# A change to a kernel

A Trainium2 kernel in Tile for eight cores. Each change is traced through the code before it is run; then its result is given, and at the end why.

## The inputs

From the reference program:

~~~python
kernel_name = 'mk_xattn_ffn_d1_seqx_r4_061976'
~~~

The reference program's inputs, by name, type and shape, before any split over the cores:

~~~text
x: bfloat16 [8, 256, 512]
ctx_2048: bfloat16 [8, 256, 512]
L0_xattn_Wq: bfloat16 [512, 512]
L0_xattn_Wk: bfloat16 [128, 512]
L0_xattn_Wv: bfloat16 [128, 512]
L0_xattn_Wfc: bfloat16 [512, 512]
L0_xattn_bfc: bfloat16 [512]
L0_ffn_gate_weight: bfloat16 [8, 512]
L0_ffn_gate_w: bfloat16 [8, 352, 512]
L0_ffn_up_w: bfloat16 [8, 352, 512]
L0_ffn_down_w: bfloat16 [8, 512, 352]
L0_ffn_sh_gate_w: bfloat16 [704, 512]
L0_ffn_sh_up_w: bfloat16 [704, 512]
L0_ffn_sh_down_w: bfloat16 [512, 704]
~~~

## The kernel

This version passes the check below. Lines that stand in the diff are not repeated here, as marked.

~~~python
from contextlib import ExitStack
import concourse.bass as bass
import concourse.tile as tile
from concourse import mybir
from concourse.libnrt import PhysicalAddress, get_dma_mask_from_physical, logical_to_physical_core_id
from concourse.masks import make_identity
from concourse.kernels.custom_comms.operand import DstId, remote_transfer
BF = mybir.dt.bfloat16
F32 = mybir.dt.float32
ALU = mybir.AluOpType
ACT = mybir.ActivationFunctionType
AX = mybir.AxisListType
ENG = mybir.EngineType
GROUPS = [list(range(8))]
ALL = ("core_a", "core_b", "hbm")
P = 128
FC = [(0, 128), (128, 128), (256, 96)]
PIECES = [(0, 1, 4, 0, 2), (1, 4, 8, 0, 1), (2, 4, 8, 1, 2)]
def input_shard_spec():
    return {
        "x": (ALL, None, None),
        "ctx_2048": (ALL, None, None),
        "L0_ffn_gate_w": (ALL, None, None),
        "L0_ffn_up_w": (ALL, None, None),
        "L0_ffn_down_w": (ALL, None, None),
        "L0_ffn_sh_gate_w": (ALL, None),
        "L0_ffn_sh_up_w": (ALL, None),
        "L0_ffn_sh_down_w": (None, ALL),
    }
def _mask(arm, r):
    first = arm.logical - arm.logical % 8
    src, dst = (logical_to_physical_core_id(first + i, arm.node_id_4, trn_type="TRN2") for i in (r, 0))
    return src, dst, get_dma_mask_from_physical(src, dst)
def kernel(tc: tile.TileContext, ins: dict, outs: list) -> None:
    nc = tc.nc
# ... lines 36 to 41 stand in the diff
        sEp = es.enter_context(tc.sbuf_pool(name="sE", bufs=6))
        stage = es.enter_context(tc.sbuf_pool(name="stage", bufs=1))
        st0_cm = tc.sbuf_pool(name="st0", bufs=1)
        st0 = st0_cm.__enter__()
# ... lines 46 to 139 stand in the diff
                else:
                    V.tensor_scalar_mul(o, i, scale)
            elif scale is None:
# ... lines 143 to 152 stand in the diff
        wfcT = big.tile([P, 4, 512], BF, name="wfcT")
        rwT = big.tile([P, 4, 8], BF, name="rwT")
        a_sh = big.tile([P, 8, 1216], BF, name="a_sh")
        a_ex = [big.tile([P, 8, 8 * fn + 512], BF, name=f"a_ex{j}") for j, (f0, fn) in enumerate(FC)]
        QM0 = big.tile([P, 2, 8, 128], BF, name="QM0")
        cc_cm = tc.collective(replica_groups=GROUPS, sems=4,
                              shared_outs=[a_sh[:], a_ex[0][:], a_ex[1][:], a_ex[2][:]])
        cc = cc_cm.__enter__()
        sems = cc.sems
# ... lines 162 to 190 stand in the diff
                if i % 2:
# ... lines 192 to 230 stand in the diff
        xb = mid.tile([P, 2, 512], F32, name="xb")
        x1 = mid.tile([P, 2, 512], F32, name="x1")
        h = mid.tile([P, 2, 512], BF, name="h")
        hT = mid.tile([P, 4, 256], BF, name="hT")
        oh = mid.tile([P, 2, 8, P], BF, name="oh")
        ohT = mid.tile([P, 8, 2, P], BF, name="ohT")
        wg = mid.tile([P, 2, 4, 8], BF, name="wg")
        wg32 = mid.tile([P, 4, 8], F32, name="wg32")
        bfcT = mid.tile([P, 4], BF, name="bfcT")
        L0 = mid.tile([P, 2, 8], F32, name="L0")
        nsg = mid.tile([P, 8], F32, name="nsg")
# ... lines 242 to 272 stand in the diff
            ptv = pt[:, 0:32].rearrange("p (i e) -> p i e", i=4)
# ... lines 274 to 282 stand in the diff
                T.matmul(pt[:, 16:24], onesm[:], rwT[:, k, :], start=(k == 0), stop=(k == 3))
            for t in range(2):
                for k in range(4):
# ... lines 286 to 348 stand in the diff
            T.matmul(rk[:, 0:8], ltri[:], Mb[:, t, :], start=(t == 0), stop=True)
# ... lines 350 to 372 stand in the diff
                sp = psS.tile([P, 4, 128], F32, name="sp")
                T.matmul(sp[:], QM0[:, t, c, :], KB[:, c, :, 0:128], start=True, stop=True)
                V.reduce_max(out=Qaug[:, t, 4 * c:4 * c + 4, 16], in_=sp[:], axis=AX.X)
# ... lines 376 to 382 stand in the diff
                for rr in range(2):
                    for kt in range(2):
                        T.matmul(st[:, rr, kt, :], KB[:, c, 2 * half + rr, kt * 128:(kt + 1) * 128], QM1[i][:, 0, :],
                                 start=True, stop=True)
                E = sEp.tile([P, 2, 2, 128], BF, name="E")
                S.activation(E[:], st[:], ACT.Exp, scale=0.25)
                Es[i, half] = E
            def stD(i, half):
                t, c = divmod(i, 8)
                if c % 4 == 0 and half == 0:
                    ovs[i // 4] = psO.tile([P, 16, 17], F32, name="ov")
                ov = ovs[i // 4]
                E = Es.pop((i, half))
                for rr in range(2):
                    for kt in range(2):
                        T.matmul(ov[:, 4 * (c % 4) + 2 * half + rr, :], E[:, rr, kt, :], V1[:, kt, c, :],
                                 start=(kt == 0), stop=(kt == 1))
# ... lines 400 to 537 stand in the diff
                V.tensor_tensor(out=fin[:, t, :], in0=acc[t][:], in1=x1[:, t, :], op=ALU.add)
        for arm in tc.SwitchCoreId([ENG.Pool]):
            rank = arm.logical % 8
            if rank:
                src_core, dst_core, mask = _mask(arm, rank)
                pa = PhysicalAddress.from_phys(dst_core)
                for i, r0, r1, t0, t1 in PIECES:
                    if r0 <= rank < r1:
                        cc.remote_dma_fused([remote_transfer(
                            dst_ids=[DstId(rid=pa.rid, pnc=pa.pnc)], dma_engine_mask=mask, remote_sem=cc.sems[i].sem,
                            src=fin[:, t0:t1, :], dst=every[:, rank, t0:t1, :])])
            else:
                cc.wait_entry_barrier(synchronizes=[every])
                for i, r0, r1, t0, t1 in PIECES:
                    n_inc = sum(bin(_mask(arm, r)[2]).count("1") for r in range(r0, r1))
                    cc.wait_inc(cc.sems[i], n_inc, acquire=[every[:, r0:r1, t0:t1, :]])
        nc.sync.dma_start(out=out[0].rearrange("(t p) d -> p t d", p=P), in_=fin[:])
        q = 0
        for i, r0, r1, t0, t1 in PIECES:
            for r in range(r0, r1):
                (nc.scalar, nc.sync)[q % 2].dma_start(out=out[r].rearrange("(t p) d -> p t d", p=P)[:, t0:t1], in_=every[:, r, t0:t1, :])
                q += 1
~~~

## The check

Each version is built for the chip and then run in the instruction-level simulator with its race detector on. The run must end, and the outputs must be finite and agree with the reference within bounds. A version can fail by a data race, a semaphore race, a deadlock, NaN or inf, wrong values, a read of memory that it has not written, or a refusal by the build. The simulator fills memory that was never written with NaN and refuses most reads of bytes that still belong to an earlier tile. Tile gives a tile its slot at its first write; tiles of one tag take their slots in the order in which the code first writes them, while other ready work may be reordered; a deadlock over slots is found when the kernel is built.

## Change 1, to the kernel above

~~~diff
--- before.py
+++ after.py
@@ -36,6 +36,7 @@
     out = outs[0]
     x, ctx = ins["x"], ins["ctx_2048"]
     V, S, G, T = nc.vector, nc.scalar, nc.gpsimd, nc.tensor
+    ORDERED = {ENG.PE, ENG.DVE, ENG.Activation}
     with ExitStack() as es:
         big = es.enter_context(tc.sbuf_pool(name="big", bufs=1))
         work = es.enter_context(tc.sbuf_pool(name="work", bufs=2))
@@ -46,94 +47,73 @@
         xs = big.tile([P, 2, 512], BF, name="xs")
         cs = st0.tile([P, 2, 512], BF, name="cs")
         wk = st0.tile([P, 512], BF, name="wk")
-        wv = st0.tile([P, 512], BF, name="wv")
         wq = st0.tile([P, 4, 512], BF, name="wq")
-        wfc = stage.tile([P, 4, 512], BF, name="wfc")
-        gw = stage.tile([P, 3, 512], BF, name="gw")
-        uw = stage.tile([P, 3, 512], BF, name="uw")
-        dw = stage.tile([P, 4, 352], BF, name="dw")
+        rx = big.tile([P, 8192], BF, name="rx")
+        every = rx[:].rearrange("p (r t d) -> p r t d", r=8, t=2)
+        wfc = rx[:, 0:2048].rearrange("p (a d) -> p a d", a=4)
+        gw = rx[:, 2048:3584].rearrange("p (a d) -> p a d", a=3)
+        uw = rx[:, 3584:5120].rearrange("p (a d) -> p a d", a=3)
+        dw = rx[:, 5120:6528].rearrange("p (a d) -> p a d", a=4)
         sg = stage.tile([88, 512], BF, name="sg")
         su = stage.tile([88, 512], BF, name="su")
-        sd = stage.tile([P, 4, 88], BF, name="sd")
+        sd = rx[:, 6528:6880].rearrange("p (a d) -> p a d", a=4)
+        wv = rx[:, 6880:7392]
+        bfcB = rx[:, 7392:7904]
         bfc = stage.tile([1, 512], BF, name="bfc")
-        bfcB = stage.tile([P, 512], BF, name="bfcB")
         rw = stage.tile([8, 512], BF, name="rw")
         wqr = ins["L0_xattn_Wq"].rearrange("(a p) d -> p a d", p=P)
         nc.sync.dma_start(out=xs[:], in_=x[0].rearrange("(t p) d -> p t d", p=P))
+        nc.scalar.dma_start(out=wk[:], in_=ins["L0_xattn_Wk"][:, :])
         nc.scalar.dma_start(out=cs[:], in_=ctx[0].rearrange("(t p) d -> p t d", p=P))
-        nc.scalar.dma_start(out=wk[:], in_=ins["L0_xattn_Wk"][:, :])
         nc.sync.dma_start(out=wq[:, 0:2], in_=wqr[:, 0:2])
         nc.sync.dma_start(out=wq[:, 2:4], in_=wqr[:, 2:4])
-        nc.scalar.dma_start(out=wv[:], in_=ins["L0_xattn_Wv"][:, :])
+        nc.sync.dma_start(out=wv, in_=ins["L0_xattn_Wv"][:, :])
         nc.sync.dma_start(out=sg[:], in_=ins["L0_ffn_sh_gate_w"][:, :])
         nc.sync.dma_start(out=su[:], in_=ins["L0_ffn_sh_up_w"][:, :])
-        nc.sync.dma_start(out=sd[:], in_=ins["L0_ffn_sh_down_w"].rearrange("(a p) f -> p a f", p=P))
-        for wt, nm in ((gw, "L0_ffn_gate_w"), (uw, "L0_ffn_up_w")):
-            nc.sync.dma_start(out=wt[:, 0:2, :], in_=ins[nm][0, 0:256].rearrange("(a p) d -> p a d", p=P))
-        nc.sync.dma_start(out=dw[:], in_=ins["L0_ffn_down_w"][0].rearrange("(a p) f -> p a f", p=P))
-        for wt, nm in ((gw, "L0_ffn_gate_w"), (uw, "L0_ffn_up_w")):
-            nc.sync.dma_start(out=wt[:96, 2, :], in_=ins[nm][0, 256:352])
-        nc.sync.dma_start(out=wfc[:], in_=ins["L0_xattn_Wfc"].rearrange("(a p) d -> p a d", p=P))
+        nc.sync.dma_start(out=sd, in_=ins["L0_ffn_sh_down_w"].rearrange("(a p) f -> p a f", p=P))
+        for wt_, nm in ((gw, "L0_ffn_gate_w"), (uw, "L0_ffn_up_w")):
+            nc.sync.dma_start(out=wt_[:, 0:2, :], in_=ins[nm][0, 0:256].rearrange("(a p) d -> p a d", p=P))
+        nc.sync.dma_start(out=dw, in_=ins["L0_ffn_down_w"][0].rearrange("(a p) f -> p a f", p=P))
+        for wt_, nm in ((gw, "L0_ffn_gate_w"), (uw, "L0_ffn_up_w")):
+            nc.sync.dma_start(out=wt_[:96, 2, :], in_=ins[nm][0, 256:352])
+        nc.sync.dma_start(out=wfc, in_=ins["L0_xattn_Wfc"].rearrange("(a p) d -> p a d", p=P))
+        nc.sync.dma_start(out=rw[:], in_=ins["L0_ffn_gate_weight"][:, :])
         nc.sync.dma_start(out=bfc[:], in_=ins["L0_xattn_bfc"][:].unsqueeze(0))
-        nc.sync.dma_start(out=bfcB[:], in_=ins["L0_xattn_bfc"][:].partition_broadcast(P))
-        nc.sync.dma_start(out=rw[:], in_=ins["L0_ffn_gate_weight"][:, :])
+        nc.sync.dma_start(out=bfcB, in_=ins["L0_xattn_bfc"][:].partition_broadcast(P))
+        dummy = st0.tile([P, 512], BF, name="dummy")
         identt = big.tile([P, P], BF, name="ident")
-        make_identity(nc, identt[:])
         ident = identt[:]
         KB = big.tile([P, 8, 4, 256], BF, name="KB")
-        every = KB[:].rearrange("p a b c -> p (a b c)").rearrange("p (r t d) -> p r t d", r=8, t=2)
         Qaug = big.tile([P, 2, 32, 32], BF, name="Qaug")
         selK = st0.tile([P, 8, 4, 32], BF, name="selK")
         shA = stage.tile([P, 1216], BF, name="shA")
         exA = [stage.tile([P, 8 * fn + 512], BF, name=f"exA{j}") for j, (f0, fn) in enumerate(FC)]
         V1 = big.tile([P, 2, 8, 17], BF, name="V1")
-        nhalf = big.tile([P, 2], F32, name="nhalf")
-        G.memset(selK[:], 0.0)
+        nhalf = big.tile([P, 1], F32, name="nhalf")
+        zero1 = big.tile([P, 1], F32, name="zero1")
+        biasK = big.tile([P, 1], F32, name="biasK")
+        def kb32(c0, c1):
+            return KB[:, c0:c1].rearrange("p a b c -> p (a b c)").bitcast(F32)
+        V.memset(dummy[:], 0.0)
+        V.memset(zero1[:], 0.0)
+        make_identity(nc, ident)
         G.memset(nhalf[:], -0.5)
-        V.memset(KB[:, 0:4], 0.0)
-        V.tensor_copy(selK[:, :, :, 0:16], ident.rearrange("p (c d) -> p c d", c=8).unsqueeze(2).to_broadcast([P, 8, 4, 16]))
-        biasK = big.tile([P, 1], F32, name="biasK")
-        V.tensor_reduce(out=biasK[:], in_=ident.rearrange("p (r s) -> p r s", s=32)[:, :, 16],
-                        op=ALU.add, axis=AX.X, negate=True)
-        G.memset(Qaug[:], 0.0)
+        G.memset(selK[:].rearrange("p a b c -> p (a b c)").bitcast(F32), 0.0)
+        G.memset(Qaug[:].rearrange("p a b c -> p (a b c)").bitcast(F32), 0.0)
         ln = {}
         def ln_stats(src, t, name):
             st = work.tile([P, 6], F32, name=name + "st")
             mv = work.tile([P, 2], F32, name=name + "mv")
             ve = work.tile([P, 1], F32, name=name + "ve")
             rs = work.tile([P, 1], F32, name=name + "rs")
+            ln[name, t] = (mv, rs)
             V.bn_stats(out=st[:], in_=src)
+            yield
             V.bn_aggr(out=mv[:], in_=st[:])
+            yield
             V.tensor_scalar_add(ve[:], mv[:, 1:2], 1e-5)
-            G.tensor_tensor(out=rs[:], in0=ve[:], in1=nhalf[:, 0:1], op=ALU.pow)
-            ln[name, t] = (mv, rs)
-            return mv, rs
-        xn = st0.tile([P, 2, 512], BF, name="xn")
-        for t in range(2):
-            mv, rs = ln_stats(xs[:, t, :], t, "ln1")
-            V.tensor_scalar(xn[:, t, :], xs[:, t, :], mv[:, 0:1], rs[:], ALU.subtract, ALU.mult)
-        V.memset(KB[:, 4:8], 0.0)
-        G.memset(V1[:], 1.0)
-        G.memset(shA[:, 704:1216], 0.0)
-        G.memset(exA[2][:, 768:1280], 0.0)
-        onesm = big.tile([P, P], BF, name="onesm")
-        G.memset(onesm[:], 1.0)
-        ltri = big.tile([P, P], BF, name="ltri")
-        G.memset(ltri[:], 1.0)
-        G.affine_select(out=ltri[:], in_=ltri[:], compare_op=ALU.is_gt, fill=0.0, base=0, pattern=[[1, P]], channel_multiplier=-1)
-        iotai = st0.tile([P, P], mybir.dt.int32, name="iotai")
-        G.iota(iotai[:], [[1, P]], base=0, channel_multiplier=0)
-        iota1 = big.tile([P, P], BF, name="iota1")
-        G.tensor_scalar_add(iota1[:], iotai[:], 1.0)
-        iota8 = big.tile([P, 8], F32, name="iota8")
-        G.tensor_copy(iota8[:], iotai[:, 0:8])
-        gsb = big.tile([P, 2, 8], F32, name="gsb")
-        G.memset(gsb[:], -3e38)
-        ei = [0]
-        def evac(o, i, eng=None, scale=None):
-            if eng is None:
-                eng = ("v", "a")[ei[0] % 2]
-                ei[0] += 1
+            G.tensor_tensor(out=rs[:], in0=ve[:], in1=nhalf[:], op=ALU.pow)
+        def evac(o, i, eng, scale=None):
             if eng == "v":
                 if scale is None:
                     V.tensor_copy(o, i)
@@ -143,10 +123,11 @@
                 S.copy(o, i)
             else:
                 S.mul(o, i, scale)
+        xn = st0.tile([P, 2, 512], BF, name="xn")
         xnT = st0.tile([P, 4, 256], BF, name="xnT")
-        cT = st0.tile([P, 4, 256], BF, name="cT")
+        cT = stage.tile([P, 4, 256], BF, name="cT")
         wkT = st0.tile([P, 4, P], BF, name="wkT")
-        wvT = st0.tile([P, 4, P], BF, name="wvT")
+        wvT = stage.tile([P, 4, P], BF, name="wvT")
         wqT = st0.tile([P, 4, 512], BF, name="wqT")
         kT = st0.tile([P, 256], BF, name="kT")
         Kp = st0.tile([P, 8, 256], BF, name="Kp")
@@ -162,29 +143,61 @@
         def bcast(i, dst, src):
             inc = cc.remote_dma_broadcast_einops(dst, src, remote_sem=sems[i], repeat="R p f -> S p R f")
             cc.wait_inc(sems[i], inc, acquire=[dst])
-        def tr4(pool, src, dst, n_in=P, n_out=P, eng=None, scale=None, name="ptr"):
+        def tr4(pool, src, dst, n_in=P, n_out=P, eng="v", scale=None, name="ptr"):
             pt = pool.tile([P, 4, 128], BF, name=name)
             for k in range(4):
                 T.transpose(pt[:n_out, k, 0:n_in], src(k), identt[:n_in, 0:n_in])
+            yield
             evac(dst, pt[:n_out, :, 0:n_in], eng, scale)
+        def run(g):
+            for _ in g:
+                pass
         def rows(w, *idx):
             return lambda k: w[idx + (slice(k * 128, (k + 1) * 128),)]
-        def qtr(pool, t, c0, n, dst, name="pq", eng="v"):
+        def qtr(pool, t, c0, n, dst, name="pf", eng="v"):
             pt = pool.tile([P, 4, 128], BF, name=name)
             for c in range(n):
                 T.transpose(pt[:, c, :], Qaug[:, t, 4 * (c0 + c):4 * (c0 + c) + 4, :].rearrange("p h s -> p (h s)"), ident)
+            yield
             evac(dst, pt[:, 0:n, :], eng)
-        with tc.psum_pool(name="ps0", bufs=3) as ps0, tc.psum_pool(name="psj", bufs=4) as psj:
-            tr4(ps0, rows(wk, slice(None)), wkT[:])
-            for t in range(2):
-                tr4(ps0, rows(cs, slice(None), t), cT[:, :, t * 128:(t + 1) * 128])
+        with tc.psum_pool(name="ps0", bufs=3) as ps0, tc.psum_pool(name="psj", bufs=4) as psj, \
+                tc.psum_pool(name="psd", bufs=1) as psd, tc.manual_schedule(engines=ORDERED):
+            pd = psd.tile([P, 512], F32, name="pd")
+            for _ in range(7):
+                T.matmul(pd[:], dummy[:, 0:128], dummy[:], start=True, stop=True)
+            V.memset(KB[:, 0:4], 0.0)
+            S.copy(kb32(4, 6), zero1[:].to_broadcast([P, 1024]))
+            g0, g1 = ln_stats(xs[:, 0, :], 0, "ln1"), ln_stats(xs[:, 1, :], 1, "ln1")
+            next(g0), next(g1)
+            tk = tr4(ps0, rows(wk, slice(None)), wkT[:])
+            next(tk)
+            next(g0), next(g1)
+            run(g0)
+            V.tensor_copy(selK[:, :, :, 0:16], ident.rearrange("p (c d) -> p c d", c=8).unsqueeze(2).to_broadcast([P, 8, 4, 16]))
+            run(tk)
+            run(g1)
+            tc0 = tr4(ps0, rows(cs, slice(None), 0), cT[:, :, 0:128], eng="a")
+            tc1 = tr4(ps0, rows(cs, slice(None), 1), cT[:, :, 128:256])
+            next(tc0), next(tc1)
+            run(tc0), run(tc1)
+            V.tensor_reduce(out=biasK[:], in_=ident.rearrange("p (r s) -> p r s", s=32)[:, :, 16],
+                            op=ALU.add, axis=AX.X, negate=True)
+            V.tensor_scalar(xn[:, 0, :], xs[:, 0, :], ln["ln1", 0][0][:, 0:1], ln["ln1", 0][1][:], ALU.subtract, ALU.mult)
+            tq = [tr4(ps0, rows(wq, slice(None), a), wqT[:, :, a * 128:(a + 1) * 128], eng="aava"[a]) for a in range(4)]
+            next(tq[0])
             kps = psj.tile([P, 512], F32, name="pj")
             for k in range(4):
                 T.matmul(kps[:, 0:256], wkT[:, k, :], cT[:, k, :], start=(k == 0), stop=(k == 3))
-            evac(kT[:], kps[:, 0:256], "v")
-            for a in range(2):
-                tr4(ps0, rows(wq, slice(None), a), wqT[:, :, a * 128:(a + 1) * 128])
-            for i in range(4):
+            run(tq[0])
+            V.tensor_copy(kT[:], kps[:, 0:256])
+            next(tq[1])
+            V.tensor_scalar(xn[:, 1, :], xs[:, 1, :], ln["ln1", 1][0][:, 0:1], ln["ln1", 1][1][:], ALU.subtract, ALU.mult)
+            run(tq[1])
+            tx = [tr4(ps0, rows(xn, slice(None), t), xnT[:, :, t * 128:(t + 1) * 128], eng="v") for t in range(2)]
+            next(tx[0])
+            run(tx[0])
+            G.memset(kb32(6, 8), 0.0)
+            def kproj(i):
                 kp2 = psj.tile([P, 2, 256], F32, name="pj")
                 for j in range(2):
                     T.matmul(kp2[:, j, :], selK[:, 2 * i + j, :, :].rearrange("p r s -> p (r s)"), kT[:], start=True, stop=True)
@@ -192,39 +205,43 @@
                     V.tensor_scalar_add(Kp[:, 2 * i:2 * i + 2, :], kp2[:], biasK[:])
                 else:
                     S.activation(Kp[:, 2 * i:2 * i + 2, :], kp2[:], ACT.Identity, bias=biasK[:])
-                if i == 1:
-                    for t in range(2):
-                        tr4(ps0, rows(xn, slice(None), t), xnT[:, :, t * 128:(t + 1) * 128])
+            kproj(0)
+            next(tq[2])
+            kproj(1)
+            next(tq[3])
+            run(tq[3])
+            run(tq[2])
             for r in range(4):
                 sl = slice(32 * r, 32 * r + 32)
                 (S.copy if r == 0 else V.tensor_copy)(KB[sl, 0:4, r, :], Kp[sl, 0:4, :])
-            for a in range(2, 4):
-                tr4(ps0, rows(wq, slice(None), a), wqT[:, :, a * 128:(a + 1) * 128])
-            for t in range(2):
+            next(tx[1])
+            run(tx[1])
+            def qproj(t, eng):
                 qps = psj.tile([P, 512], F32, name="pj")
                 for k in range(4):
                     T.matmul(qps[:], xnT[:, k, t * 128:(t + 1) * 128], wqT[:, k, :], start=(k == 0), stop=(k == 3))
-                evac(Qaug[:, t, :, 0:16], qps[:].rearrange("p (h d) -> p h d", d=16), "av"[t])
-                if t == 0:
-                    qtr(ps0, 0, 0, 4, QM0[:, 0, 0:4, :], name="ptr")
-                    qtr(ps0, 0, 4, 4, QM0[:, 0, 4:8, :], name="ptr", eng="a")
+                evac(Qaug[:, t, :, 0:16], qps[:].rearrange("p (h d) -> p h d", d=16), eng)
+            qproj(0, "a")
+            kproj(2)
+            kproj(3)
+            run(qtr(ps0, 0, 0, 4, QM0[:, 0, 0:4, :], name="ptr"))
+            qproj(1, "a")
+            run(qtr(ps0, 0, 4, 4, QM0[:, 0, 4:8, :], name="ptr"))
             for r in range(4):
                 sl = slice(32 * r, 32 * r + 32)
-                (S.copy if r == 0 else V.tensor_copy)(KB[sl, 4:8, r, :], Kp[sl, 4:8, :])
-            tr4(ps0, rows(wv, slice(None)), wvT[:])
-            for t in range(2):
-                vps = psj.tile([P, 512], F32, name="pj")
-                for k in range(4):
-                    T.matmul(vps[:, 0:128], cT[:, k, t * 128:(t + 1) * 128], wvT[:, k, :], start=(k == 0), stop=(k == 3))
-                evac(V1[:, t, :, 0:16], vps[:, 0:128].rearrange("p (g d) -> p g d", g=8), "a")
-            shv = shA[:, 0:704].rearrange("p (k f) -> p k f", k=4)
-            tr4(ps0, rows(sg, slice(None)), shv[:, :, 0:88], n_in=88, eng="a")
-            tr4(ps0, rows(su, slice(None)), shv[:, :, 88:176], n_in=88, eng="a")
-            tr4(ps0, lambda k: sd[:, k, :], shA[:88, 704:1216].rearrange("p (k f) -> p k f", k=4), n_out=88, eng="a", scale=0.5)
-            bcast(0, a_sh[:], shA[:])
+                (G.tensor_copy if r < 2 else V.tensor_copy)(KB[sl, 4:8, r, :], Kp[sl, 4:8, :])
+        G.memset(V1[:], 1.0)
+        G.memset(shA[:, 704:1216].bitcast(F32), 0.0)
+        G.memset(exA[2][:, 768:1280].bitcast(F32), 0.0)
         st0_cm.__exit__(None, None, None)
         mid = es.enter_context(tc.sbuf_pool(name="mid", bufs=1))
         sA = es.enter_context(tc.sbuf_pool(name="sA", bufs=2))
+        onesm = mid.tile([P, P], BF, name="onesm")
+        ltri = mid.tile([P, P], BF, name="ltri")
+        iotai = mid.tile([P, P], mybir.dt.int32, name="iotai")
+        iota1 = mid.tile([P, P], BF, name="iota1")
+        iota8 = mid.tile([P, 8], F32, name="iota8")
+        gsb = mid.tile([P, 2, 8], F32, name="gsb")
         att = mid.tile([P, 2, 512], BF, name="att")
         attT = mid.tile([P, 4, 256], BF, name="attT")
         xsT = mid.tile([P, 4, 256], BF, name="xsT")
@@ -242,31 +259,51 @@
         wt = mid.tile([P, 2, 8], BF, name="wt")
         Mb = mid.tile([P, 2, 8], BF, name="Mb")
         ws = mid.tile([P, 8], F32, name="ws")
+        cnt = mid.tile([P, 8], mybir.dt.int32, name="cnt")
+        smx = mid.tile([P, 4], F32, name="smx")
         fin = mid.tile([P, 2, 512], BF, name="fin")
-        for t in range(2):
-            G.tensor_tensor(out=xb[:, t, :], in0=xs[:, t, :], in1=bfcB[:], op=ALU.add)
-        fill = []
+        def tables():
+            G.memset(onesm[:], 1.0)
+            G.memset(ltri[:], 1.0)
+            G.affine_select(out=ltri[:], in_=ltri[:], compare_op=ALU.is_gt, fill=0.0, base=0, pattern=[[1, P]], channel_multiplier=-1)
+            G.iota(iotai[:], [[1, P]], base=0, channel_multiplier=0)
+            G.tensor_scalar_add(iota1[:], iotai[:], 1.0)
+            G.tensor_copy(iota8[:], iotai[:, 0:8])
+            G.memset(gsb[:], -3e38)
+            for t in range(2):
+                G.tensor_tensor(out=xb[:, t, :], in0=xs[:, t, :], in1=bfcB, op=ALU.add)
+            G.memset(rx[:, 7904:8192].bitcast(F32), 0.0)
+        def f_v(pool, t):
+            vps = pool.tile([P, 512], F32, name="pf")
+            for k in range(4):
+                T.matmul(vps[:, 0:128], cT[:, k, t * 128:(t + 1) * 128], wvT[:, k, :], start=(k == 0), stop=(k == 3))
+            yield
+            evac(V1[:, t, :, 0:16], vps[:, 0:128].rearrange("p (g d) -> p g d", g=8), "v")
+        shv = shA[:, 0:704].rearrange("p (k f) -> p k f", k=4)
+        def f_sd(pool):
+            yield from tr4(pool, lambda k: sd[:, k, :], shA[:88, 704:1216].rearrange("p (k f) -> p k f", k=4),
+                           n_out=88, eng="a", scale=0.5, name="pf")
+            bcast(0, a_sh[:], shA[:])
+            tables()
+        fills = [lambda p: tr4(p, rows(wv, slice(None)), wvT[:], eng="a", name="pf"),
+                 lambda p: tr4(p, rows(sg, slice(None)), shv[:, :, 0:88], n_in=88, eng="a", name="pf"),
+                 lambda p: tr4(p, rows(su, slice(None)), shv[:, :, 88:176], n_in=88, eng="a", name="pf"),
+                 lambda p: f_v(p, 0), lambda p: f_v(p, 1), f_sd]
+        def f_gate(pool, j, fn, w, off, eng):
+            v = exA[j][:, 0:8 * fn].rearrange("p (k w f) -> p k w f", k=4, w=2)
+            return tr4(pool, lambda k: w[:fn, j, k * 128:(k + 1) * 128], v[:, :, off, :], n_in=fn, eng=eng, name="pf")
+        def f_down(pool, j, f0, fn):
+            yield from tr4(pool, lambda k: dw[:, k, f0:f0 + fn],
+                           exA[j][:fn, 8 * fn:8 * fn + 512].rearrange("p (k f) -> p k f", k=4), n_out=fn, eng="v", scale=0.5, name="pf")
+            bcast(1 + j, a_ex[j][:], exA[j][:])
         for j, (f0, fn) in enumerate(FC):
-            v = exA[j][:, 0:8 * fn].rearrange("p (k w f) -> p k w f", k=4, w=2)
-            def gate(pool, j=j, fn=fn, v=v):
-                tr4(pool, lambda k: gw[:fn, j, k * 128:(k + 1) * 128], v[:, :, 0, :], n_in=fn, eng="a", name="pf")
-            def up(pool, j=j, fn=fn, v=v):
-                tr4(pool, lambda k: uw[:fn, j, k * 128:(k + 1) * 128], v[:, :, 1, :], n_in=fn, eng="v", name="pf")
-            def down(pool, j=j, f0=f0, fn=fn):
-                tr4(pool, lambda k: dw[:, k, f0:f0 + fn],
-                    exA[j][:fn, 8 * fn:8 * fn + 512].rearrange("p (k f) -> p k f", k=4), n_out=fn, eng="a", scale=0.5, name="pf")
-                bcast(1 + j, a_ex[j][:], exA[j][:])
-            fill += [gate, up, down]
-        def f_wfc(a):
-            return lambda pool: tr4(pool, rows(wfc, slice(None), a), wfcT[:, :, a * 128:(a + 1) * 128], eng="va"[a % 2], name="pf")
-        def f_rw(pool):
-            tr4(pool, rows(rw, slice(None)), rwT[:], n_in=8, eng="v", name="pf")
-        def f_xsT(t):
-            return lambda pool: tr4(pool, rows(xs, slice(None), t), xsT[:, :, t * 128:(t + 1) * 128], eng="av"[t], name="pf")
+            fills += [lambda p, j=j, fn=fn: f_gate(p, j, fn, gw, 0, "a"), lambda p, j=j, fn=fn: f_gate(p, j, fn, uw, 1, "v"),
+                      lambda p, j=j, f0=f0, fn=fn: f_down(p, j, f0, fn)]
         def f_bfcT(pool):
             pt = pool.tile([P, 512], F32, name="pf")
             for k in range(4):
                 T.matmul(pt[:, k:k + 1], bfc[0:1, k * 128:(k + 1) * 128], onesm[0:1, 0:1], start=True, stop=True)
+            yield
             evac(bfcT[:], pt[:, 0:4], "v")
         def f_wg(pool):
             pt = pool.tile([P, 512], F32, name="pf")
@@ -274,9 +311,10 @@
             for i in range(4):
                 for a in range(4):
                     T.matmul(ptv[:, i, :], wfc[:, a, i * 128:(i + 1) * 128], rwT[:, a, :], start=(a == 0), stop=(a == 3))
+            yield
             V.tensor_copy(wg32[:], ptv)
-            V.tensor_copy(wg[:, 0], wg32[:])
-            V.tensor_tensor(out=wg[:, 1], in0=wg32[:], in1=wg[:, 0], op=ALU.subtract)
+            G.tensor_copy(wg[:, 0], wg32[:])
+            G.tensor_tensor(out=wg[:, 1], in0=wg32[:], in1=wg[:, 0], op=ALU.subtract)
         def f_L0(pool):
             pt = pool.tile([P, 512], F32, name="pf")
             for k in range(4):
@@ -286,63 +324,84 @@
                     T.matmul(pt[:, 8 * t:8 * t + 8], xsT[:, k, t * 128:(t + 1) * 128], rwT[:, k, :], start=(k == 0), stop=False)
                 for k in range(4):
                     T.matmul(pt[:, 8 * t:8 * t + 8], bfcT[:, k:k + 1].to_broadcast([P, P]), rwT[:, k, :], start=False, stop=(k == 3))
+            yield
             V.tensor_copy(L0[:], pt[:, 0:16].rearrange("p (t e) -> p t e", t=2))
             V.tensor_scalar_mul(nsg[:], pt[:, 16:24], -1.0)
-        fill += [f_wfc(0), f_wfc(1), f_wfc(2), f_wfc(3), f_rw, f_bfcT, f_xsT(0), f_xsT(1), f_wg, f_L0]
-        z1s = {}
-        def m_attT(pool, t, name, eng):
-            tr4(pool, rows(att, slice(None), t), attT[:, :, t * 128:(t + 1) * 128], eng=eng, name=name)
-        def m_proj(pool, t, name):
+        fills += [lambda p, a=a: tr4(p, rows(wfc, slice(None), a), wfcT[:, :, a * 128:(a + 1) * 128], eng="vavv"[a], name="pf") for a in range(4)]
+        fills += [lambda p: tr4(p, rows(rw, slice(None)), rwT[:], n_in=8, eng="v", name="pf"), f_bfcT,
+                  lambda p: tr4(p, rows(xs, slice(None), 0), xsT[:, :, 0:128], eng="a", name="pf"),
+                  lambda p: tr4(p, rows(xs, slice(None), 1), xsT[:, :, 128:256], eng="v", name="pf"), f_wg, f_L0]
+        def chain_a(t, pool, name, eng):
+            ta = tr4(pool, rows(att, slice(None), t), attT[:, :, t * 128:(t + 1) * 128], eng=eng, name=name)
+            next(ta)
+            run(ta)
+            yield
             pp = pool.tile([P, 512], F32, name=name)
             for k in range(4):
                 T.matmul(pp[:], attT[:, k, t * 128:(t + 1) * 128], wfcT[:, k, :], start=(k == 0), stop=(k == 3))
-            V.tensor_tensor(out=x1[:, t, :], in0=pp[:], in1=xb[:, t, :], op=ALU.add)
-            mv, rs = ln_stats(x1[:, t, :], t, "ln2")
-            V.tensor_scalar(h[:, t, :], x1[:, t, :], mv[:, 0:1], rs[:], ALU.subtract, ALU.mult)
-        def m_logits(pool, t, name):
-            mv, rs = ln["ln2", t]
             lg = pool.tile([P, 512], F32, name=name)
             for k in range(4):
                 for p in range(2):
                     T.matmul(lg[:, 0:8], attT[:, k, t * 128:(t + 1) * 128], wg[:, p, k, :],
                              start=(k == 0 and p == 0), stop=(k == 3 and p == 1))
+            yield
+            V.tensor_tensor(out=x1[:, t, :], in0=pp[:], in1=xb[:, t, :], op=ALU.add)
             z1 = work.tile([P, 8], F32, name="z1")
             V.tensor_tensor(out=z1[:], in0=lg[:, 0:8], in1=L0[:, t, :], op=ALU.add)
+            yield
+            yield from ln_stats(x1[:, t, :], t, "ln2")
+            mv, rs = ln["ln2", t]
             z = work.tile([P, 8], F32, name="z")
+            ln["z", t] = z
             V.scalar_tensor_tensor(out=z[:], in0=nsg[:], scalar=mv[:, 0:1], in1=z1[:], op0=ALU.mult, op1=ALU.add)
+        def make_h(t, eng):
+            mv, rs = ln["ln2", t]
+            eng.tensor_scalar(h[:, t, :], x1[:, t, :], mv[:, 0:1], rs[:], ALU.subtract, ALU.mult)
+        def chain_b(t):
+            mv, rs = ln["ln2", t]
+            z = ln["z", t]
             V.tensor_reduce(out=gsb[:, t, 0:4], in_=z[:].rearrange("p (g e) -> p g e", e=2), op=ALU.max, axis=AX.X)
+            yield
             g8 = work.tile([P, 8], F32, name="g8")
             V.max(out=g8[:], in_=gsb[:, t, :])
+            yield
             pen = work.tile([P, 4], F32, name="pen")
             V.tensor_scalar(pen[:], gsb[:, t, 0:4], g8[:, 1:2], -1e30, ALU.is_lt, ALU.mult)
-            me = work.tile([P, 8], F32, name="me")
-            V.tensor_tensor(out=me[:].rearrange("p (g e) -> p g e", e=2), in0=z[:].rearrange("p (g e) -> p g e", e=2),
-                            in1=pen[:].unsqueeze(2).to_broadcast([P, 4, 2]), op=ALU.add)
-            M = None
-            for i in range(2):
-                m8 = work.tile([P, 8], F32, name=f"m8{i}")
-                V.max(out=m8[:], in_=me[:])
-                ix = work.tile([P, 8], mybir.dt.uint32, name=f"ix{i}")
-                V.max_index(out=ix[:], in_max=m8[:], in_values=me[:])
-                ixf = work.tile([P, 1], F32, name=f"ixf{i}")
-                V.tensor_copy(ixf[:], ix[:, 0:1])
-                if i == 0:
-                    M = work.tile([P, 8], F32, name="Ma")
-                    V.tensor_scalar(M[:], iota8[:], ixf[:], None, ALU.is_equal)
-                    me2 = work.tile([P, 8], F32, name="me2")
-                    V.scalar_tensor_tensor(out=me2[:], in0=M[:], scalar=-2e30, in1=me[:], op0=ALU.mult, op1=ALU.add)
-                    me = me2
-                else:
-                    V.scalar_tensor_tensor(out=Mb[:, t, :], in0=iota8[:], scalar=ixf[:], in1=M[:], op0=ALU.is_equal, op1=ALU.add)
             le = work.tile([P, 8], F32, name="le")
             V.tensor_scalar(le[:], z[:], g8[:, 0:1], rs[:], ALU.subtract, ALU.mult)
             ex = work.tile([P, 8], F32, name="ex")
             sm = work.tile([P, 1], F32, name="sm")
             S.activation(ex[:], le[:], ACT.Exp, accum_out=sm[:])
-            rsm = work.tile([P, 1], F32, name="rsm")
-            V.reciprocal(rsm[:], sm[:])
+            yield
+            me = work.tile([P, 8], F32, name="me")
+            V.tensor_tensor(out=me[:].rearrange("p (g e) -> p g e", e=2), in0=z[:].rearrange("p (g e) -> p g e", e=2),
+                            in1=pen[:].unsqueeze(2).to_broadcast([P, 4, 2]), op=ALU.add)
+            yield
+            M = work.tile([P, 8], F32, name="Ma")
+            for i in range(2):
+                m8 = work.tile([P, 8], F32, name=f"m8{i}")
+                V.max(out=m8[:], in_=me[:])
+                yield
+                ix = work.tile([P, 8], mybir.dt.uint32, name=f"ix{i}")
+                V.max_index(out=ix[:], in_max=m8[:], in_values=me[:])
+                yield
+                ixf = work.tile([P, 1], F32, name=f"ixf{i}")
+                V.tensor_copy(ixf[:], ix[:, 0:1])
+                yield
+                if i == 0:
+                    V.tensor_scalar(M[:], iota8[:], ixf[:], None, ALU.is_equal)
+                    rsm = work.tile([P, 1], F32, name="rsm")
+                    V.reciprocal(rsm[:], sm[:])
+                    yield
+                    me2 = work.tile([P, 8], F32, name="me2")
+                    V.scalar_tensor_tensor(out=me2[:], in0=M[:], scalar=-2e30, in1=me[:], op0=ALU.mult, op1=ALU.add)
+                    me = me2
+                    yield
+                else:
+                    V.scalar_tensor_tensor(out=Mb[:, t, :], in0=iota8[:], scalar=ixf[:], in1=M[:], op0=ALU.is_equal, op1=ALU.add)
+                    yield
             V.scalar_tensor_tensor(out=wt[:, t, :], in0=ex[:], scalar=rsm[:], in1=Mb[:, t, :], op0=ALU.mult, op1=ALU.mult)
-        def m_rank(pool, t, name):
+        def rank(t, pool, name):
             rk = pool.tile([P, 512], F32, name=name)
             if t == 1:
                 T.matmul(rk[:, 0:8], onesm[:], Mb[:, 0, :], start=True, stop=False)
@@ -350,23 +409,24 @@
             if t == 1:
                 for u in range(2):
                     T.matmul(rk[:, 8:16], onesm[:], Mb[:, u, :], start=(u == 0), stop=(u == 1))
-                cnt = mid.tile([P, 8], mybir.dt.int32, name="cnt")
-                V.tensor_scalar(cnt[:], rk[:, 8:16], 1.0, 128.0, ALU.max, ALU.min)
-            else:
-                cnt = None
+            yield
             rp = work.tile([P, 8], BF, name="rp")
             V.scalar_tensor_tensor(out=rp[:], in0=rk[:, 0:8], scalar=1.0, in1=Mb[:, t, :], op0=ALU.add, op1=ALU.mult)
-            V.tensor_tensor(out=oh[:, t], in0=iota1[:].unsqueeze(1).to_broadcast([P, 8, P]),
-                            in1=rp[:].unsqueeze(2).to_broadcast([P, 8, P]), op=ALU.is_equal)
-            return cnt
-        def m_ohT(pool, t, half, name, eng):
+            if t == 1:
+                V.tensor_scalar(cnt[:], rk[:, 8:16], 1.0, 128.0, ALU.max, ALU.min)
+            yield rp
+        def onehot(t, rp, e0, e1, eng):
+            eng.tensor_tensor(out=oh[:, t, e0:e1], in0=iota1[:].unsqueeze(1).to_broadcast([P, e1 - e0, P]),
+                              in1=rp[:, e0:e1].unsqueeze(2).to_broadcast([P, e1 - e0, P]), op=ALU.is_equal)
+        def ohT4(t, half, pool, name, eng):
             pt = pool.tile([P, 4, 128], BF, name=name)
             for e in range(4):
                 T.transpose(pt[:, e, :], oh[:, t, 4 * half + e, :], ident)
+            yield
             evac(ohT[:, 4 * half:4 * half + 4, t, :], pt[:], eng)
         with tc.psum_pool(name="psS", bufs=2) as psS, tc.psum_pool(name="psT", bufs=3) as psT, \
                 tc.psum_pool(name="psO", bufs=1) as psO, tc.psum_pool(name="psF", bufs=2) as psF, \
-                tc.manual_schedule(engines={ENG.PE}):
+                tc.manual_schedule(engines=ORDERED):
             Es, ovs, QM1 = {}, {}, {}
             def stA(i):
                 t, c = divmod(i, 8)
@@ -376,7 +436,7 @@
             def stB(i):
                 t, c = divmod(i, 8)
                 QM1[i] = work.tile([P, 1, 128], BF, name="QM1", bufs=4)
-                qtr(psF, t, c, 1, QM1[i][:], name="pf")
+                return qtr(psF, t, c, 1, QM1[i][:])
             def stC(i, half):
                 t, c = divmod(i, 8)
                 st = psT.tile([P, 2, 2, 128], F32, name="st")
@@ -400,138 +460,217 @@
                 if c % 4 == 3 and half == 1:
                     rc = work.tile([P, 16], F32, name="rc")
                     V.reciprocal(rc[:], ov[:, :, 16])
+                    V.tensor_reduce(out=smx[:, i // 4:i // 4 + 1], in_=ov[:, :, 16], op=ALU.max, axis=AX.X)
                     V.tensor_tensor(out=att[:, t, (c // 4) * 256:(c // 4) * 256 + 256].rearrange("p (h d) -> p h d", d=16),
                                     in0=ov[:, :, 0:16], in1=rc[:].unsqueeze(2).to_broadcast([P, 16, 16]), op=ALU.mult)
-            late_fill = {13: [lambda p: m_attT(p, 0, "pf", "a")], 14: [lambda p: m_proj(p, 0, "pf")],
-                         15: [lambda p: m_logits(p, 0, "pf")],
-                         17: [lambda p: tr4(p, rows(h, slice(None), 0), hT[:, :, 0:128], eng="a", name="pf")],
-                         18: [lambda p: m_rank(p, 0, "pf")],
-                         19: [lambda p: m_ohT(p, 0, 0, "pf", "v"), lambda p: m_ohT(p, 0, 1, "pf", "a")]}
-            late_fill[2] = [lambda p: qtr(p, 1, 0, 4, QM0[:, 1, 0:4, :], name="pf")]
-            late_fill[3] = [lambda p: qtr(p, 1, 4, 4, QM0[:, 1, 4:8, :], name="pf")]
+            def tile0():
+                ca = chain_a(0, psF, "pf", "a")
+                next(ca)
+                yield
+                next(ca)
+                next(ca)
+                yield
+                yield from ca
+                yield
+                make_h(0, G)
+                yield from chain_b(0)
+                yield
+                r = rank(0, psF, "pf")
+                next(r)
+                yield
+                rp = next(r)
+                onehot(0, rp, 0, 8, V)
+                yield
+                th = tr4(psF, rows(h, slice(None), 0), hT[:, :, 0:128], eng="a", name="pf")
+                next(th)
+                yield
+                run(th)
+                yield
+                for half in range(2):
+                    to = ohT4(0, half, psF, "pf", "va"[half])
+                    next(to)
+                    yield
+                    run(to)
+            c0 = tile0()
+            plan = {0: 3, 1: 3, 2: 1, 3: 1, 4: 2, 5: 2, 6: 2, 7: 2, 8: 2, 9: 2, 10: 2, 11: 3}
+            extra = {2: [lambda p: qtr(p, 1, 0, 4, QM0[:, 1, 0:4, :])], 3: [lambda p: qtr(p, 1, 4, 4, QM0[:, 1, 4:8, :], eng="a")]}
             for i in range(16 + 4):
-                todo = list(late_fill.get(i, []))
-                while fill and i < 13 and len(todo) < 2 - (i % 3 == 2):
-                    todo.append(fill.pop(0))
+                todo = list(extra.get(i, []))
+                todo += [fills.pop(0) for _ in range(plan.get(i, 0)) if fills]
+                def slot(n=2, i=i, todo=todo):
+                    if todo:
+                        run(todo.pop(0)(psF))
+                    elif i >= 12:
+                        for _ in range(n):
+                            next(c0, None)
                 if i < 16:
                     stA(i)
                 if 0 <= i - 3 < 16:
                     stC(i - 3, 0)
                 if 0 <= i - 4 < 16:
                     stD(i - 4, 0)
-                if todo:
-                    todo.pop(0)(psF)
+                slot()
                 if 0 <= i - 1 < 16:
-                    stB(i - 1)
+                    b = stB(i - 1)
+                    next(b)
                 if 0 <= i - 3 < 16:
                     stC(i - 3, 1)
+                if 0 <= i - 1 < 16:
+                    run(b)
                 if 0 <= i - 4 < 16:
                     stD(i - 4, 1)
-                for f in todo:
-                    f(psF)
-            assert not fill
+                slot()
+                while todo:
+                    slot()
+            assert not fills
+            run(c0)
         cc_cm.__exit__(None, None, None)
         cc = es.enter_context(tc.collective(replica_groups=GROUPS, sems=3, shared_outs=[every]))
         with tc.psum_pool(name="psA", bufs=1) as psA, tc.psum_pool(name="psY", bufs=2) as psY, \
-                tc.psum_pool(name="psG", bufs=1) as psG, tc.manual_schedule(engines={ENG.PE}):
+                tc.psum_pool(name="psG", bufs=1) as psG, tc.manual_schedule(engines=ORDERED):
             acc = [psA.tile([P, 512], F32, name=f"acc{t}") for t in range(2)]
             gu = [[psG.tile([P, 512], F32, name=f"gu{b}{w}") for w in range(2)] for b in range(2)]
             started = [False, False]
             turn = [0]
-            def silu_mul(g, u, n, fn, width, name):
-                gv, uv = (b[:fn, 0:n * width] for b in (g, u))
+            def silu_mul(b, n, fn):
+                gv, uv = (x_[:fn, 0:n * P] for x_ in b)
                 th = sA.tile([P, 512], F32, name="th")
-                S.activation(th[:fn, 0:n * width], gv, ACT.Tanh, scale=0.5)
+                S.activation(th[:fn, 0:n * P], gv, ACT.Tanh, scale=0.5)
+                yield
                 sl = sA.tile([P, 512], F32, name="sl")
-                V.scalar_tensor_tensor(out=sl[:fn, 0:n * width], in0=th[:fn, 0:n * width], scalar=1.0, in1=gv, op0=ALU.add, op1=ALU.mult)
+                V.scalar_tensor_tensor(out=sl[:fn, 0:n * P], in0=th[:fn, 0:n * P], scalar=1.0, in1=gv, op0=ALU.add, op1=ALU.mult)
                 a = sA.tile([P, 512], BF, name="a", bufs=3)
-                V.tensor_tensor(out=a[:fn, 0:n * width], in0=uv, in1=sl[:fn, 0:n * width], op=ALU.mult)
-                return a
+                V.tensor_tensor(out=a[:fn, 0:n * P], in0=uv, in1=sl[:fn, 0:n * P], op=ALU.mult)
+                yield a
+            def banks():
+                turn[0] += 1
+                return gu[turn[0] % 2]
             def shared_gu(t, g):
-                b = gu[turn[0] % 2]
-                turn[0] += 1
+                b = banks()
                 for r in range(4):
                     for w in range(2):
                         for k in range(4):
                             c0 = k * 176 + w * 88
                             T.matmul(b[w][:88, r * 128:(r + 1) * 128], a_sh[:, 4 * g + r, c0:c0 + 88], hT[:, k, t * 128:(t + 1) * 128],
                                      start=(k == 0), stop=(k == 3))
-                return silu_mul(b[0], b[1], 4, 88, 128, "sh")
+                return silu_mul(b, 4, 88)
             def to_acc(t, lhsT, rhs, last=False):
                 T.matmul(acc[t][:], lhsT, rhs, start=not started[t], stop=last)
                 started[t] = True
             def shared_down(t, g, a):
                 for r in range(4):
                     to_acc(t, a[:88, r * 128:(r + 1) * 128], a_sh[:88, 4 * g + r, 704:1216])
-            m_attT(psY, 1, "py", "v")
-            m_proj(psY, 1, "py")
-            for b in gu:
-                for w in range(2):
-                    T.matmul(b[w][:], KB[:, 0, 0, 0:128], Qaug[:, 0, 0:16, :].rearrange("p h s -> p (h s)"), start=True, stop=True)
-            a00 = shared_gu(0, 0)
-            m_logits(psY, 1, "py")
-            a01 = shared_gu(0, 1)
-            shared_down(0, 0, a00)
-            tr4(psY, rows(h, slice(None), 1), hT[:, :, 128:256], eng="a", name="py")
-            cnt = m_rank(psY, 1, "py")
-            a10 = shared_gu(1, 0)
-            shared_down(0, 1, a01)
-            _, regs = nc.values_load_multi_w_load_instructions(cnt[0:1, :], engines=[ENG.PE], min_val=1, max_val=128,
-                                                               skip_runtime_bounds_check_because="clamped to 1..128 when written")
-            sr = [T.shape_register(e) for e in range(8)]
-            for i in range(2):
-                T.move_shape(sr[4 * i:4 * i + 4], [[(1, v)] for v in regs[4 * i:4 * i + 4]])
             def wslot():
                 pw = psY.tile([P, 512], F32, name="py")
                 for e in range(8):
                     for t in range(2):
                         T.matmul(pw[:, e:e + 1], oh[:, t, e, :], wt[:, t, e:e + 1], start=(t == 0), stop=(t == 1))
+                yield
                 V.tensor_copy(ws[:], pw[:, 0:8])
             def gather(e):
                 hg = psY.tile([P, 4, 128], F32, name="py")
                 for k in range(4):
                     for t in range(2):
                         T.matmul(hg[:, k, :], h[:, t, k * 128:(k + 1) * 128], oh[:, t, e, :], start=(t == 0), stop=(t == 1))
+                yield
                 hs = sA.tile([P, 4, 128], BF, name="hs", bufs=3)
                 evac(hs[:], hg[:], "a")
-                return hs
-            def expert_gu(e, hs):
-                b = gu[turn[0] % 2]
-                turn[0] += 1
+                yield hs
+            def expert_gu(e, hs, sr):
+                b = banks()
                 for j, (f0, fn) in enumerate(FC):
                     for w in range(2):
                         for k in range(4):
                             c0 = k * 2 * fn + w * fn
                             T.matmul(b[w][:, j * 128:(j + 1) * 128].shape_from_register(sr[e]), a_ex[j][:, e, c0:c0 + P],
                                      hs[:, k, :].shape_from_register(sr[e]), start=(k == 0), stop=(k == 3))
-                return silu_mul(b[0], b[1], 3, P, 128, "ex")
+                return silu_mul(b, 3, P)
             def expert_down(e, a):
                 y = psY.tile([P, 512], F32, name="py")
                 for j, (f0, fn) in enumerate(FC):
                     T.matmul(y[:], a[:fn, j * 128:(j + 1) * 128], a_ex[j][:fn, e, 8 * fn:8 * fn + 512], start=(j == 0), stop=(j == 2))
+                yield
                 ys = sA.tile([P, 512], BF, name="ys")
                 S.activation(ys[:], y[:], ACT.Copy, scale=ws[:, e:e + 1])
-                return ys
+                yield ys
             def scatter(e, ys):
                 for t in range(2):
                     to_acc(t, ohT[:, e, t, :], ys[:], last=(e == 7))
+            c1 = chain_a(1, psY, "py", "v")
+            next(c1)
+            next(c1)
+            for b in gu:
+                for w in range(2):
+                    T.matmul(b[w][:], KB[:, 0, 0, 0:128], Qaug[:, 0, 0:16, :].rearrange("p h s -> p (h s)"), start=True, stop=True)
+            s00 = shared_gu(0, 0)
+            next(c1)
+            next(s00)
+            run(c1)
+            b1 = chain_b(1)
+            next(b1), next(b1)
+            s01 = shared_gu(0, 1)
+            a00 = next(s00)
+            make_h(1, V)
+            next(b1)
+            next(s01)
+            th = tr4(psY, rows(h, slice(None), 1), hT[:, :, 128:256], eng="a", name="py")
+            next(th)
+            run(th)
+            shared_down(0, 0, a00)
+            for _ in range(4):
+                next(b1)
+            a01 = next(s01)
+            run(b1)
+            s10 = shared_gu(1, 0)
+            next(s10)
+            rk = rank(1, psY, "py")
+            next(rk)
+            rp = next(rk)
+            onehot(1, rp, 0, 4, V)
+            onehot(1, rp, 4, 8, V)
+            shared_down(0, 1, a01)
+            a10 = next(s10)
+            _, regs = nc.values_load_multi_w_load_instructions(cnt[0:1, :], engines=[ENG.PE], min_val=1, max_val=128,
+                                                               skip_runtime_bounds_check_because="clamped to 1..128 when written")
+            sr = [T.shape_register(e) for e in range(8)]
+            for i in range(2):
+                T.move_shape(sr[4 * i:4 * i + 4], [[(1, v)] for v in regs[4 * i:4 * i + 4]])
             hss, aas, yss = {}, {}, {}
-            hss[0] = gather(0)
-            a11 = shared_gu(1, 1)
+            ga = gather(0)
+            next(ga)
+            s11 = shared_gu(1, 1)
+            hss[0] = next(ga)
+            next(s11)
             shared_down(1, 0, a10)
-            wslot()
-            m_ohT(psY, 1, 0, "py", "v")
-            m_ohT(psY, 1, 1, "py", "v")
-            hss[1] = gather(1)
-            aas[0] = expert_gu(0, hss[0])
+            ga = gather(1)
+            next(ga)
+            hss[1] = next(ga)
+            a11 = next(s11)
+            ex0 = expert_gu(0, hss[0], sr)
+            next(ex0)
+            w_ = wslot()
+            next(w_)
+            run(w_)
+            aas[0] = next(ex0)
+            for half in range(2):
+                to = ohT4(1, half, psY, "py", "va"[half])
+                next(to)
+                run(to)
             shared_down(1, 1, a11)
             for e in range(1, 10):
+                if e < 8:
+                    ex = expert_gu(e, hss[e], sr)
+                    next(ex)
                 if e + 1 < 8:
-                    hss[e + 1] = gather(e + 1)
+                    ga = gather(e + 1)
+                    next(ga)
+                    hss[e + 1] = next(ga)
+                if 0 <= e - 1 < 8:
+                    dn = expert_down(e - 1, aas[e - 1])
+                    next(dn)
+                    yss[e - 1] = next(dn)
                 if e < 8:
-                    aas[e] = expert_gu(e, hss[e])
-                if 0 <= e - 1 < 8:
-                    yss[e - 1] = expert_down(e - 1, aas[e - 1])
+                    aas[e] = next(ex)
                 if 0 <= e - 2 < 8:
                     scatter(e - 2, yss[e - 2])
             for t in range(2):
~~~

### Trace

1. The diff, hunk by hunk.
 - Setup: `ORDERED` names PE, DVE and Activation. One tile `rx` `[P, 8192]` BF now holds `wfc`, `gw`, `uw`, `dw`, `sd`, `wv` and `bfcB`, and `every` becomes a view of `rx` instead of `KB`. Adds `dummy`, `zero1` and `kb32`; `nhalf` shrinks. `ln_stats` becomes a generator.
 - `cT` and `wvT` move from `st0` to `stage`.
 - `tr4` and `qtr` become generators. The first block gains bank pool `psd` and manual order on three engines; `KB` is zeroed by V, S and G in parts.
 - V, shared-weight and `bcast(0)` work moves into `fills`. Tables move to `mid`; `smx` is added.
 - The router splits into `chain_a`, `make_h`, `chain_b`, `rank`, `onehot` and `ohT4`. The attention loop gets `plan`, `extra` and `tile0`.
 - The FFN block becomes generators under `ORDERED`.

2. PSUM banks. First block: `ps0` 3, `psj` 4, `psd` 1, so 8. Second: 2+3+1+2 = 8. Third: `acc0` and `acc1`, `psY` 2, four `gu`, so 8. All fit the 8 banks.

3. SBUF bytes per partition, added because the layout grew.
 - `big`: 2048 + 16384 (`rx`) + 256 + 16384 (`KB`) + 4096 + 544 + 96 + 4096 + 64 + 19456 + 24576·2 + 20480 + 4096 = 137152.
 - `stage`: 4·1024 + 2048 + 1024 + 2432 + 8704 = 18304. `sE`: 6144. `work`: about 2816.
 - `mid`: 1376 for the tables, 6144, 20480 and 2592, so 30592. `sA`: 4096 + 4096 + 3072 + 3072 + 2048 = 16384.
 - Total 211392, against about 208 KiB. It fits by about 1400 bytes; `st0` (24064) is gone by then. Whether the collective takes any SBUF is not shown.

4. Does the first block block itself over `ptr` (3 slots)? `tk` is run before `tc0` and `tc1` are written; both are run before `next(tq[0])`. Later `tq[2]` and `tq[3]` are open together and evacuated before `tx[1]`. At most two are live. In `psj` each tile is read immediately or a few lines later. No reader of a waiting slot stands after the wait.

5. Fill count: `fills` is 6 + 9 + 4 + 6 = 25. `plan` pops 3+3+1+1+7·2+3 = 25, so `assert not fills` holds. At i=2, `extra` gives one `qtr` and `plan` one fill.

6. `pf` has 2 slots. Can `tile0` hold both while `stB` asks for one? `chain_a` writes `pp` and `lg` before one yield, but `tile0` calls `next(ca)` twice in succession, so both are read within one step. `rk`, `hT` and `ohT` each hold one slot over a yield; at most one `stB` tile comes between, and `run(b)` reads it. That closes it. `tile0` starts at i=12; att for t=0 finished at i=11 through `stD(7, 1)`.

7. SBUF rotations. `E`: at most four live of six. `QM1`: i-1, i-2 and i-3, three of four. `ys`: `yss[e-1]` is written while `yss[e-2]` is live, two of two, with `yss[e-3]` already scattered. `hs` and `a`: at most two or three of three. `th` for s10 comes after `a00` and `a01`. All have their releases earlier in code.

8. `gu` turns: s00 uses index 1, s01 0, s10 1, s11 0, ex0 1, e=1 0. `a00 = next(s00)` stands before s10's matmuls, and `a01` before s11's. `aas[1] = next(ex)` stands before e=3 returns to index 0. The warm-up matmul still fills the banks before register-shaped writes leave columns out.

9. `chain_b` yields 13 times; calls are 2 + 1 + 4, then `run`. `M`, `rsm` and `Mb` follow code order. `rank` yields nothing first and `rp` second, as its callers expect. `cnt` is written at t=1 before its register load.

10. GPSIMD operands: new G work (`tensor_copy` of `Kp`, `make_h(0, G)`, `wg` from `wg32`) is all in SBUF. The Trainium skill's PSUM page bars GPSIMD from PSUM; `V.tensor_copy(wg32[:], ptv)` and `V.tensor_copy(ws[:], ...)` keep that reading on VectorE. F32 bitcasts start at 4-byte multiples (704·2 = 1408, 7904·2 = 15808).

11. Who writes `every` before it is read? The final loop is outside `tc.SwitchCoreId([ENG.Pool])`: `(nc.scalar, nc.sync)[q % 2].dma_start(out=out[r]..., in_=every[:, r, t0:t1, :])` is issued on all eight cores. Only rank 0 gets remote data: senders go to `_mask(arm, rank)`'s core 0, and only its arm acquires. On ranks 1 to 7 the DMA therefore reads the local content of `rx`. Before, that content was `KB`, wholly zeroed by `V.memset(KB[:, 0:4], 0.0)` and `V.memset(KB[:, 4:8], 0.0)`.

12. Is all of `rx` written locally? `wfc` covers columns 0–2047 fully, `dw` 5120–6527, `sd` 6528–6879, `wv` 6880–7391, `bfcB` 7392–7903, and `G.memset(rx[:, 7904:8192].bitcast(F32), 0.0)` the tail. `gw` is 2048–3583: its third block, columns 3072–3583, is loaded by `wt_[:96, 2, :]`, so partitions 96–127 are never written. `uw`'s third block, columns 4608–5119, has the same gap. No printed line clears either; the diff prints the whole setup contiguously, and the transposes read only `w[:fn, j, ...]`.

13. Which output reads meet the gaps? Columns 3072–3583 are r=3, t=0, read by piece 0. Columns 4608–5119 are r=4, t=1, read by piece 2. Both are whole 128-partition DMAs, so on ranks 1 to 7 they take 32 partitions × 512 elements of never-written memory, twice. On rank 0 the remote writes fill them first. The tail memset shows that full initialisation was intended but covers only the last 288 columns.

14. Race over `every` on rank 0: the staging reads end with `f_wg` and `bfcB`'s G add, before the second `tc.collective`, opened with `shared_outs=[every]`. No fault seen there.

15. Weighing: slots, banks and bytes close, with a thin SBUF margin. The unwritten rows under `gw` and `uw` are read on seven cores on every schedule. The forecast is a read of never-written memory. What remains open is whether the ranks that do not collect are held to it.

Verdict before the run: it reads memory that it has not written, or goes out of bounds (chance of passing: 22 in 100).

### Result

The version read memory that it had not written, or went out of bounds.

~~~text
concourse.bass_interp.WorkerFailure: Worker process crashed during simulation: 2 (exit code 1)
Worker 2 raised RuntimeError: Attempt to read data for sbuf tensor rx_113 (id: 10) accessed memory that's partially uninitialized
~~~

## Trying a fix

Steps 11 to 13 found it: worker 2's output DMAs read `rx` through `every`, with partitions 96 to 127 of columns 3072–3583 and 4608–5119 unwritten. The message names `rx_113`, not columns. Both rectangles need local values; zeroing them beside the tail memset completes that initialisation.

~~~diff
--- before.py
+++ after.py
@@ -274,4 +274,6 @@
                 G.tensor_tensor(out=xb[:, t, :], in0=xs[:, t, :], in1=bfcB, op=ALU.add)
             G.memset(rx[:, 7904:8192].bitcast(F32), 0.0)
+            G.memset(rx[96:128, 3072:3584].bitcast(F32), 0.0)
+            G.memset(rx[96:128, 4608:5120].bitcast(F32), 0.0)
         def f_v(pool, t):
             vps = pool.tile([P, 512], F32, name="pf")
~~~

With both rectangles zeroed, loads and memsets cover all 8192 columns on 128 partitions. The new writes miss the `[:96]` loads and transposes, start at partition 96, use aligned F32 views, and add no SBUF bytes. They precede the second collective in code, as the tail memset does, so rank 0's arrivals should stay guarded. The remaining risk is a race or wrong value that the early stop hid. Chance of passing: 81 in 100.

The patched version passed the check.

The run confirms that zeroing the two rectangles cures the fault for the check, and that no second fault stood behind it; the patched version was not run on a chip. The two memsets were tested only together, so the run does not show that each is needed. They add two Pool writes; every part of the change is kept. No other printed place shows the same gap.

## Why change 1 failed

The rule that decides the case is the check's own: a version fails if a `dma_start` reads SBUF memory that it has not written, on any core, whether or not that core's output is used. The closing copies stand after the rank switch, and the join pads the announced count on the cores that receive nothing, so there the copies read whatever the core itself wrote. Before the change two memsets over all of `KB` protected them.

What a chip's SBUF would hold in the gaps is not known from these runs, since no chip was run. The kernel before the change copied out `KB` remnants on the other ranks and passed.

On a chip. Only the checker objects to this; by the code and the pages no harm to the result on a chip follows (not run).

The trace in hindsight. Steps 11 to 13 decided it, and they hold. Recounted, the sums of the trace hold as well: SBUF 211392 bytes, 25 fills, 13 yields, 8 banks in each block.

The first result settles step 15's open doubt: ranks that do not collect are held to the rule, since worker 2 must be one, as on rank 0 the arrivals fill the gaps before the copies. The patched version settles that the slots, banks and space examined in steps 2 to 9 do not fail the check.

To carry over. When a receive buffer is moved onto staging memory and every core later copies all of it out, check partition by partition that the local loads, partial-partition ones included, write every byte on the cores that receive nothing.
